# A change to a kernel

A Trainium2 kernel in raw Bass. Each change is traced through the code before it is run; then its result is given, and at the end why.

## The inputs

From the reference program:

~~~python
kernel_name = 'mk_prb_d1_jaxref_r8_15db8b'
_drawn_inputs = setup_inputs
def setup_inputs(seed: int=0):
    np.random.seed(seed)
    _w = jnp.asarray
    def _L0_attn_setup():
        import jax, jax.numpy as jnp
        import numpy as np
        B, S, D, H = (4, 256, 128, 16)
        DK = D // H
        def apply_rope(x, pos, inv_freq):
            sincos = pos[:, :, None].astype(jnp.float32) * inv_freq
            sin = jnp.repeat(jnp.sin(sincos), 2, axis=-1)[:, None]
            cos = jnp.repeat(jnp.cos(sincos), 2, axis=-1)[:, None]
            x_rot = jnp.stack([-x[..., 1::2], x[..., ::2]], axis=-1).reshape(x.shape)
            return x * cos + x_rot * sin
        key = jax.random.key(seed)
        ks = jax.random.split(key, 5)
        scale = 1.0 / np.sqrt(D)
        x = jax.random.normal(ks[0], (B, S, D), dtype=jnp.float32)
        W_q = jax.random.normal(ks[1], (D, D), dtype=jnp.float32) * scale
        W_k = jax.random.normal(ks[2], (D, D), dtype=jnp.float32) * scale
        W_v = jax.random.normal(ks[3], (D, D), dtype=jnp.float32) * scale
        W_o = jax.random.normal(ks[4], (D, D), dtype=jnp.float32) * scale
        return {'x': x, 'W_q': W_q, 'W_k': W_k, 'W_v': W_v, 'W_o': W_o}
    _L0_attn_in = _L0_attn_setup()
    def _L0_ffn_setup():
        import jax, jax.numpy as jnp
        import numpy as np
        E, K, D, F = (8, 2, 128, 512)
        EPS = 1e-06
        B, S = (2, 128)
        key = jax.random.key(seed)
        ks = jax.random.split(key, 6)
        s_in = 1.0 / np.sqrt(D)
        s_mid = 1.0 / np.sqrt(F)
        return {'x': jax.random.normal(ks[0], (B, S, D), dtype=jnp.float32), 'Wg': jax.random.normal(ks[1], (D, E), dtype=jnp.float32) * s_in, 'gamma': jnp.ones((E, D), dtype=jnp.float32), 'beta': jnp.zeros((E, D), dtype=jnp.float32), 'W1': jax.random.normal(ks[2], (E, D, F), dtype=jnp.float32) * s_in, 'b1': jnp.zeros((E, F), dtype=jnp.float32), 'W2': jax.random.normal(ks[3], (E, F, D), dtype=jnp.float32) * s_mid, 'b2': jnp.zeros((E, D), dtype=jnp.float32)}
    _L0_ffn_in = _L0_ffn_setup()
    _d = {'L0_attn_x': _L0_attn_in['x'], 'L0_attn_W_q': _L0_attn_in['W_q'], 'L0_attn_W_k': _L0_attn_in['W_k'], 'L0_attn_W_v': _L0_attn_in['W_v'], 'L0_attn_W_o': _L0_attn_in['W_o'], 'L0_ffn_Wg': _L0_ffn_in['Wg'], 'L0_ffn_gamma': _L0_ffn_in['gamma'], 'L0_ffn_beta': _L0_ffn_in['beta'], 'L0_ffn_W1': _L0_ffn_in['W1'], 'L0_ffn_b1': _L0_ffn_in['b1'], 'L0_ffn_W2': _L0_ffn_in['W2'], 'L0_ffn_b2': _L0_ffn_in['b2']}
    _x0 = _d['L0_attn_x']
    _d['L0_attn_x'] = jax.random.normal(jax.random.fold_in(jax.random.key(seed), 1), (4, 1024, 128), dtype=_x0.dtype)
    del _x0
    return _d
def setup_inputs(seed=0):
    import zlib
    import numpy as np
    out = dict(_drawn_inputs(seed))
    spreads = {'L0_ffn_gamma': (1.0, 0.2),
     'L0_ffn_beta': (0.0, 0.316),
     'L0_ffn_b1': (0.0, 0.319),
     'L0_ffn_b2': (0.0, 0.1)}
    factors = {}
    for name, (base, spread) in spreads.items():
        noise = np.random.default_rng([zlib.crc32(name.encode()), seed]).standard_normal(out[name].shape)
        drawn = base * np.exp(spread * noise) if base else spread * noise
        out[name] = jnp.asarray(drawn.astype(out[name].dtype))
    for name, factor in factors.items():
        out[name] = (out[name] * factor).astype(out[name].dtype)
    return out
~~~

## The kernel

This version passes the check below. Parts that the changes do not touch are left out, as marked.

~~~python
import math
from contextlib import ExitStack
import numpy as np
import concourse.bass as bass
from concourse import mybir
F32 = mybir.dt.float32
BF16 = mybir.dt.bfloat16
I32 = mybir.dt.int32
U32 = mybir.dt.uint32
ALU = mybir.AluOpType
ACT = mybir.ActivationFunctionType
AX = mybir.AxisListType
P = 128
B, S, D = 4, 1024, 128
H, DK = 16, 8
E, F = 8, 512
T = B * S // P
TB = S // P
CH = 512
PAIRS = B * H // 2
PB = PAIRS // B
PARTS = 3
ROWS = PARTS * PARTS * DK
KR = ROWS + PARTS
LOADS = 2 * PARTS * PARTS
KB = S // P
FC = F // P
SLOT_TILES = 72
BODY = 6
W_LEN = F + F + FC + 2 + D
W2_AT, B1_AT, GA_AT, BE_AT, B2_AT = F, 2 * F, 2 * F + FC, 2 * F + FC + 1, 2 * F + FC + 2
SCALE = 1.0 / math.sqrt(DK)
SAFE = 60.0
MID = 8
ITERS = PAIRS // 2
def build(nc, x_d, wq_d, wk_d, wv_d, wo_d, wg_d, gamma_d, beta_d, w1_d, b1_d, w2_d, b2_d, cos_d, sin_d, const_d,
          out_d):
    ctx = ExitStack()
    with ctx:
        def sb(name, shape, dt=F32):
            return ctx.enter_context(nc.sbuf_tensor(name, shape, dt))
        def sem(name):
            return ctx.enter_context(nc.semaphore(name))
        parts_d = [nc.dram_tensor(f"parts_{s}", [PARTS, PAIRS, 2 * DK, S], BF16, kind="Internal").ap()
                   for s in "qk"]
        xs_d = nc.dram_tensor("slot_in", [(SLOT_TILES + 1) * P, D], F32, kind="Internal").ap()
        ys_d = nc.dram_tensor("slot_out", [SLOT_TILES * P, D], F32, kind="Internal").ap()
# ... lines 48 to 53 left out
        ring = sb("ring", [P, 8, CH])
        prod_c = [ring[:, k, :] for k in range(4)]
        prod_s = [ring[:, 4 + k, :] for k in range(4)]
        probs = [ring[:, 2 * k:2 * k + 2, :] for k in range(4)]
        work = sb("work", [P, 3 * PARTS * CH // 2])
        part = work[:, :].bitcast(BF16).rearrange("p (k i c) -> p k i c", k=3, i=PARTS)
        cos = sb("cos", [P, S])
        sin = sb("sin", [P, S])
        const = sb("const", [P, 4 * P])
        ident, before = const[:, 0:P], const[:, P:2 * P]
        same_head = const[:, 2 * P:3 * P]
        iota_e, iota_t = const[:, 3 * P:3 * P + E], const[:, 3 * P + E:3 * P + E + SLOT_TILES + 1]
        ones = sb("ones", [P, P])
        wr = sb("wr", [P, 4, D])
        wT = sb("wT", [P, 4, D])
        wvg = sb("wvg", [P, D + E])
        woT = sb("woT", [P, D])
        rows = sb("rows", [P, D])
        w_all = sb("w_all", [P, E, W_LEN])
        w_tile = [sb(f"w_tile{k}", [P, W_LEN]) for k in range(3)]
        qs = [sb(f"qs{k}", [P, 2, S], BF16) for k in range(2)]
        ks = [sb(f"ks{k}", [P, 2, S], BF16) for k in range(2)]
        v_aug = [sb(f"v_aug{k}", [P, KB, 2, 32]) for k in range(2)]
        acc_s = sb("acc_s", [P, CH])
        rec = sb("rec", [P, 4, 4])
        stats = sb("stats", [P, T, 6])
# ... lines 80 to 87 left out
        exp_s = sb("exp_s", [P, 4, E])
        exp_i = sb("exp_i", [P, 2, E], I32)
        slot_f = sb("slot_f", [P, 2, T])
        slot = sb("slot", [P, 2, T], U32)
        owner_f = sb("owner_f", [1, 2, SLOT_TILES + 1])
        owner = sb("owner", [1, SLOT_TILES + 1], I32)
        peak = sb("peak", [P, 2, 2 * B])
        peak2 = sb("peak2", [P, 4, B])
        flag_f = sb("flag_f", [1, 2, 1])
        flag = sb("flag", [1, 1], I32)
        tiles = [work[:, k * P:(k + 1) * P] for k in range(3 * PARTS * CH // 2 // P)]
        xt, xsT, ys, oT, fin = tiles[0:3], tiles[3:5], tiles[5:7], tiles[7:9], tiles[0:4]
        hT = [work[:, (9 + FC * k) * P:(9 + FC * (k + 1)) * P].rearrange("p (c n) -> p c n", c=FC) for k in range(2)]
        mx = sb("mx", [P, 2 * TB])
        mrow = wr[0:2 * TB, 0:3, :]
        mpart = sb("mpart", [2 * TB, PARTS, P], BF16)
        sc = [ctx.enter_context(nc.psum_tensor(f"sc{k}", [P, 2 * CH], F32)) for k in range(3)]
        acc = [ctx.enter_context(nc.psum_tensor(f"acc{k}", [P, CH], F32)) for k in range(2)]
        x_in = [sem(f"x_in{b}") for b in range(B)]
        w_in, rows_in, const_in, rope_in, gate_in, exp_in = (
            sem(n) for n in ("w_in", "rows_in", "const_in", "rope_in", "gate_in", "exp_in"))
# ... lines 109 to 112 left out
        xtr, xtr_out, proj, rope_out, v_mm, v_out = (sem(n) for n in
                                                     ("xtr", "xtr_out", "proj", "rope_out", "v_mm", "v_out"))
        rope_sum, hi_ok, mid_in, mid_ok, lo_ok = (sem(n) for n in
                                                            ("rope_sum", "hi_ok", "mid_in", "mid_ok", "lo_ok"))
        part_out = [sem(f"part_out{k}") for k in range(3)]
        gap_ok, gate_exp, pick_ok, rank_mm, slot_ok, owner_ok = (sem(n) for n in
                                                                 ("gap_ok", "gate_exp", "pick_ok", "rank_mm",
                                                                  "slot_ok", "owner_ok"))
        bound_in, bound_mm, bound_ok, bound_tr, flag_ok = (sem(n) for n in
                                                           ("bound_in", "bound_mm", "bound_ok", "bound_tr",
                                                            "flag_ok"))
        base_ok = sem("base_ok")
        qk_in = [sem(f"qk_in{k}") for k in range(2)]
        v_ok, s_mm, e_ok, pv_mm, acc_ok, acc_tr, norm_ok = (sem(n) for n in
                                                                   ("v_ok", "s_mm", "e_ok", "pv_mm",
                                                                    "acc_ok", "acc_tr", "norm_ok"))
        m_mm, m_red, m_tr, m_split, m_in, m_chain, m_seen, rec_ok = (sem(n) for n in
# ... lines 130 to 138 left out
        block = ctx.enter_context(nc.Block())
        def wait(eng, s, value):
            if not isinstance(value, int) or value > 0:
                eng.wait_ge(s, value)
        def steps():
            return [(4 * b + 2 * c + s, b, c, s) for b in range(B) for c in range(2) for s in range(2)]
        def token_tile(batch, half, c):
            return batch * TB + half * (TB // 2) + c
        @block.sync
        def _(sp):
            for b in range(B):
                sp.dma_start(x[:, b * TB:(b + 1) * TB, :],
                             x_d[b].rearrange("(t p) d -> p t d", p=P)).then_inc(x_in[b], 16)
            sp.dma_start(cos[:, :], cos_d).then_inc(rope_in, 16)
            sp.dma_start(sin[:, :], sin_d).then_inc(rope_in, 16)
            for e in range(E):
                sp.dma_start(w_all[:, e, 0:F], w1_d[e]).then_inc(exp_in, 16)
                sp.dma_start(w_all[:, e, W2_AT:W2_AT + F].rearrange("p (c d) -> p c d", c=FC),
                             w2_d[e].rearrange("(c p) d -> p c d", p=P)).then_inc(exp_in, 16)
                sp.dma_start(w_all[:, e, B2_AT:B2_AT + D], b2_d[e:e + 1, :].to_broadcast([P, D])).then_inc(exp_in, 16)
            for n, b, c, s in steps():
                sp.wait_ge(lo_ok, n + 1)
                for i in range(PARTS):
                    dst = parts_d[s][i, b * PB:(b + 1) * PB, :, c * CH:(c + 1) * CH]
                    sp.dma_start(dst.rearrange("a r t -> (a r) t"), part[:, n % 3, i, :]).then_inc(part_out[n % 3], 16)
            def load_pair(p, k):
                wait(sp, s_mm, 16 * (p - 1))
                for side, dst in ((0, qs[k]), (1, ks[k])):
                    for i in range(PARTS):
                        for j in range(PARTS):
                            r = (PARTS * i + j) * DK
                            src = parts_d[side][(i, j)[side], bass.ds(p, 1), :, :]
                            src = src.rearrange("o (a d) t -> (o d) a t", a=2)
                            sp.dma_start(dst[r:r + DK, :, :], src).then_inc(qk_in[k], 16)
            for k in range(3):
                sp.wait_ge(part_out[k], 16 * PARTS * len(steps()[k::3]))
            sp.wait_ge(stack_ok, 1)
            load_pair(0, 0)
            load_pair(1, 1)
# ... lines 178 to 180 left out
            def tile_io(i, j):
                t = BODY * i + j
                wait(sp, xt_tr, t)
                sp.dma_start(xt[(j + 2) % 3], xs_d[bass.ds((t + 2) * P, P), :]).then_inc(xt_in[(j + 2) % 3], 16)
            def tile_store(i, j):
                t = BODY * i + j
                sp.wait_ge(y_ok, t + 1)
                sp.dma_start(ys_d[bass.ds(t * P, P), :], ys[j % 2]).then_inc(y_out[j % 2], 16)
            sp.wait_ge(scattered, 16 * 2 * T)
            for t in range(2):
                sp.dma_start(xt[t], xs_d[t * P:(t + 1) * P, :]).then_inc(xt_in[t], 16)
            for j in range(BODY):
                tile_io(0, j)
# ... lines 194 to 220 left out
        def _(pool):
# ... lines 222 to 231 left out
            for k in range(2):
                nc.gpsimd.memset(v_aug[k][:, :, :, DK:DK + 1], 1.0).then_inc(v_one, 1)
            for n, b, c, s in steps():
                pool.wait_ge(rope_out, 2 * (n + 1))
                nc.gpsimd.tensor_tensor(prod_c[n % 4], prod_c[n % 4], prod_s[n % 4], ALU.add).then_inc(rope_sum, 1)
            pool.wait_ge(xn_ok, T)
            pool.wait_ge(zeroed, 48)
            for t in range(T):
                nc.gpsimd.tensor_scalar(xh[:, t, :], xn[:, t, :], small[:, 7, t:t + 1], None,
                                        ALU.mult).then_inc(xh_ok, 1)
            pool.wait_ge(slot_ok, 2)
            pool.wait_ge(xh_ok, T)
            for t in range(T):
                for k in range(2):
                    pool.indirect_dma_start(out=xs_d[:, :],
                                            out_offset=bass.IndirectOffsetOnAxis(ap=slot[:, k, t:t + 1], axis=0),
                                            in_=xh[:, t, :], in_offset=None).then_inc(scattered, 16)
            pool.wait_ge(flag_ok, 1)
            fast = pool.value_load(flag[0:1, 0:1], min_val=0, max_val=1)
            def pair_io(p, k):
                wait(pool, pv_mm, 8 * (p - 1))
                nc.gpsimd.tensor_copy(v_aug[k][:, :, :, 0:DK],
                                      v_all[:, bass.ds(p, 1), :, :].rearrange("p o k (a d) -> p (o k) a d", a=2)
                                      ).then_inc(v_ok, 1)
                with pool.If(fast == 0):
                    pool.wait_ge(m_split, p + 1)
                    pool.sem_inc(m_seen)
                    for i in range(PARTS):
                        pool.dma_start(qs[k][ROWS + i:ROWS + i + 1, :, :].rearrange("o a (q c) -> o (a q) c", c=P),
                                       mpart[:, i, :]).then_inc(m_in, 16)
            pool.wait_ge(v_out, 4 * T)
            pool.wait_ge(v_one, 2)
            pair_io(0, 0)
# ... lines 265 to 280 left out
        def _(pe):
            pe.wait_ge(const_in, 16)
            pe.wait_ge(w_in, 64)
            for k in range(4):
                last = nc.tensor.transpose(sc[0][:, k * D:(k + 1) * D], wr[:, k, :], ident)
            last.then_inc(wtr, 1)
            pe.wait_ge(rows_in, 48)
            nc.tensor.transpose(sc[0][:, CH:CH + 48], rows[0:48, :], ident[0:48, 0:48]).then_inc(rtr, 1)
            pe.wait_ge(wtr_out, 6)
            pe.wait_ge(rtr_out, 3)
            pe.wait_ge(gate_in, 16)
            for b in range(B):
                pe.wait_ge(xn_ok, TB * (b + 1))
                wait(pe, xtr_out, b)
                for t in range(TB):
                    last = nc.tensor.transpose(sc[2][:, t * P:(t + 1) * P], xn[:, b * TB + t, :], ident)
                last.then_inc(xtr, 1)
                pe.wait_ge(xtr_out, b + 1)
                for c in range(2):
                    src = xnT[:, b * S + c * CH:b * S + (c + 1) * CH]
                    for s in range(2):
                        n = 4 * b + 2 * c + s
                        wait(pe, rope_out, 2 * (n - 1))
                        for r in range(2):
                            last = nc.tensor.matmul(sc[s][:, r * CH:(r + 1) * CH], wT[:, 2 * s + r, :], src,
                                                    start=True, stop=True)
                        last.then_inc(proj, 1)
                    for g in range(2):
                        q = 4 * b + 2 * c + g
                        wait(pe, v_out, 8 * (q - 1))
                        for u in range(2):
                            t = 2 * q + u
                            last = nc.tensor.matmul(acc[q % 2][:, u * (D + E):(u + 1) * (D + E)],
                                                    xnT[:, t * P:(t + 1) * P], wvg[:, :], start=True, stop=True)
                        last.then_inc(v_mm, 1)
            pe.wait_ge(pick_ok, 1)
            pe.wait_ge(v_out, 4 * T)
            nc.tensor.matmul(acc[0][:, 0:T * E], before, cnt[:, 0, :, :], start=True, stop=True)
            nc.tensor.matmul(acc[0][:, T * E:2 * T * E], ones[:, :], cnt[:, 0, :, :], start=True,
                             stop=True).then_inc(rank_mm, 1)
            pe.wait_ge(bound_in, 1)
            nc.tensor.matmul(acc[1][:, 0:B], same_head, peak2[:, 2, :], start=True, stop=True).then_inc(bound_mm, 1)
            pe.wait_ge(bound_ok, 1)
            nc.tensor.transpose(acc[1][0:1, P:2 * P], peak2[:, 3, 0:1], ident).then_inc(bound_tr, 1)
            pe.wait_ge(flag_ok, 1)
            pe.wait_ge(slot_ok, 2)
            fast = pe.value_load(flag[0:1, 0:1], min_val=0, max_val=1)
            def scores(k, u, a, kb):
                for half in range(2):
                    last = nc.tensor.matmul(sc[u][:, half * CH:(half + 1) * CH], ks[k][0:KR, a, kb * P:(kb + 1) * P],
                                            qs[k][0:KR, a, half * CH:(half + 1) * CH], start=True, stop=True)
                last.then_inc(s_mm, 1)
            def maxima(p, k):
                wait(pe, e_ok, 16 * p)
                for n in range(2 * TB):
                    a, q = n // TB, n % TB
                    if n >= 2:
                        pe.wait_ge(m_red, 16 * p + n - 1)
                    for half in range(2):
                        last = nc.tensor.matmul(sc[n % 2][:, half * CH:(half + 1) * CH],
                                                qs[k][0:ROWS, a, q * P:(q + 1) * P],
                                                ks[k][0:ROWS, a, half * CH:(half + 1) * CH], start=True, stop=True)
                    last.then_inc(m_mm, 1)
                pe.wait_ge(m_red, 16 * (p + 1))
                nc.tensor.transpose(sc[2][0:2 * TB, 0:P], mx[:, :], ident).then_inc(m_tr, 1)
                pe.wait_ge(m_in, 48 * (p + 1))
            def enter_pair(i, k):
                p = 2 * i + k
                pe.wait_ge(qk_in[k], 16 * LOADS * (i + 1))
                with pe.If(fast == 0):
                    maxima(p, k)
            def untangle(p, k):
                pe.wait_ge(acc_ok, p + 1)
                for c in range(4):
                    last = nc.tensor.transpose(acc[k][:, c * P:(c + 1) * P], acc_s[:, c * P:(c + 1) * P], ident)
                last.then_inc(acc_tr, 1)
            def attend(i, first, last_iter):
                for s in range(2 * KB):
# ... lines 359 to 373 left out
                    if kb == 0:
                        pe.wait_ge(v_ok, p + 1)
                        if not (first and k == 0):
                            wait(pe, norm_ok, p - 1)
                    pe.wait_ge(e_ok, 32 * i + 2 * s + 2)
                    for a in range(2):
# ... lines 380 to 393 left out
            def tile_in(i, j):
                pe.wait_ge(xt_in[j % 3], 16 * (BODY // 3 * i + j // 3 + 1))
                nc.tensor.transpose(sc[2][:, (j % 2) * CH:(j % 2) * CH + P], xt[j % 3], ident).then_inc(xt_tr, 1)
            def layer_one(t, j):
                pe.wait_ge(xsT_ok, t + 1)
                for c in range(FC):
                    mm = nc.tensor.matmul(sc[0][:, (j % 2) * CH + c * P:(j % 2) * CH + (c + 1) * P],
                                          w_tile[j % 3][:, c * P:(c + 1) * P], xsT[j % 2],
                                          start=True, stop=True)
                mm.then_inc(h_mm, 1)
            def layer_two(t, j):
                pe.wait_ge(relu_ok, t + 1)
                wait(pe, y_ok, t - 1)
                for c in range(FC):
                    mm = nc.tensor.matmul(sc[1][:, (j % 2) * CH:(j % 2) * CH + D], hT[j % 2][:, c, :],
                                          w_tile[j % 3][:, W2_AT + c * D:W2_AT + (c + 1) * D],
                                          start=(c == 0), stop=(c == FC - 1))
                mm.then_inc(y_mm, 1)
            def expert_body(i, first):
                for j in range(BODY):
                    t = BODY * i + j
                    tile_in(i, j + 1)
                    layer_one(t, j)
                    if not (first and j == 0):
                        layer_two(t - 1, j + BODY - 1)
# ... lines 419 to 431 left out
            for t in range(T):
                b, q = t // TB, t % TB
                wait(pe, oT_ok, t - 1)
                nc.tensor.transpose(sc[0][:, (t % 2) * CH:(t % 2) * CH + P], att[:, b, q, :],
                                    ident).then_inc(o_tr, 1)
                if t > 0:
                    project(pe, t - 1, sc, oT, woT, oT_ok, fin_ok, o_mm, nc, wait)
            project(pe, T - 1, sc, oT, woT, oT_ok, fin_ok, o_mm, nc, wait)
        @block.scalar
        def _(act):
            act.dma_start(const[:, :], const_d).then_inc(const_in, 16)
            for k, w in enumerate((wq_d, wk_d, wv_d, wo_d)):
                act.dma_start(wr[:, k, :], w).then_inc(w_in, 16)
            act.dma_start(rows[0:32, :], b1_d.rearrange("e (c p) -> (e c) p", p=P)).then_inc(rows_in, 16)
            act.dma_start(rows[32:40, :], gamma_d).then_inc(rows_in, 16)
            act.dma_start(rows[40:48, :], beta_d).then_inc(rows_in, 16)
            act.dma_start(wvg[:, D:D + E], wg_d).then_inc(gate_in, 16)
            for k in range(2):
                act.wait_ge(ln_var, k + 1)
                nc.scalar.activation(small[:, 9 + k, :], small[:, 3 + 2 * k, :], ACT.Sqrt).then_inc(ln_sqrt, 1)
            def high(n):
                act.wait_ge(rope_sum, n + 1)
                wait(act, part_out[n % 3], 16 * PARTS * (n // 3))
                nc.scalar.copy(part[:, n % 3, 0, :], prod_c[n % 4]).then_inc(hi_ok, 1)
            def middle(n):
                act.wait_ge(mid_in, n + 1)
                nc.scalar.copy(part[:, n % 3, 1, :], prod_c[n % 4]).then_inc(mid_ok, 1)
            def columns(b):
                act.wait_ge(xtr, b + 1)
                nc.scalar.copy(xnT[:, b * S:(b + 1) * S], sc[2][:, :]).then_inc(xtr_out, 1)
            columns(0)
            for b in range(B):
                for c in range(2):
                    for g in range(2):
                        n = 4 * b + 2 * c + g
                        high(n)
                        q = n
                        act.wait_ge(v_mm, q + 1)
                        for u in range(2):
                            t = 2 * q + u
                            src = acc[q % 2][:, u * (D + E):(u + 1) * (D + E)]
                            nc.scalar.copy(v_all[:, b * PB:(b + 1) * PB, t % TB, :],
                                           src[:, 0:D].rearrange("p (a w) -> p a w", a=PB)).then_inc(v_out, 2)
                            nc.scalar.copy(score[:, t, :], src[:, D:D + E]).then_inc(v_out, 2)
                        if c == 1 and g == 1 and b + 1 < B:
                            columns(b + 1)
                        middle(n)
            act.wait_ge(gap_ok, 1)
            nc.scalar.activation(small[:, 1, :], small[:, 0, :], ACT.Exp).then_inc(gate_exp, 1)
            def attend(i):
                for u in range(4 * KB):
                    s = u // 2
                    act.wait_ge(s_mm, 32 * i + u + 1)
                    if u % 2 == 0:
                        wait(act, pv_mm, 16 * i + s - 1)
                    nc.scalar.activation(probs[u % 4], sc[u % 32 % 3][:, :].rearrange("p (h c) -> p h c", h=2),
                                         ACT.Exp, scale=SCALE).then_inc(e_ok, 1)
            act.wait_ge(flag_ok, 1)
            attend(0)
            with act.Fori(1, MID) as i:
                attend(i)
            def exp_unit(i, u):
                act.wait_ge(s_mm, 32 * i + u + 1)
                if u % 2 == 0:
                    wait(act, pv_mm, 16 * i + u // 2 - 1)
                nc.scalar.activation(probs[u % 4], sc[u % 3][:, :].rearrange("p (h c) -> p h c", h=2),
                                     ACT.Exp, scale=SCALE).then_inc(e_ok, 1)
            exp_unit(MID, 0)
            exp_unit(MID, 1)
            def relu(i, j):
                t = BODY * i + j
                act.wait_ge(h_mm, t + 1)
                wait(act, y_mm, t - 1)
                for c in range(FC):
                    a = nc.scalar.activation(hT[j % 2][:, c, :], sc[0][:, (j % 2) * CH + c * P:
                                                                       (j % 2) * CH + (c + 1) * P],
                                             ACT.Relu, bias=w_tile[j % 3][:, B1_AT + c:B1_AT + c + 1])
                a.then_inc(relu_ok, 1)
# ... lines 510 to 518 left out
            for t in range(T):
                act.wait_ge(o_tr, t + 1)
                wait(act, o_mm, t - 1)
                nc.scalar.copy(oT[t % 2], sc[0][:, (t % 2) * CH:(t % 2) * CH + P]).then_inc(oT_ok, 1)
        @block.vector
        def _(v):
            chain = [0]
            def link(ins):
                chain[0] += 1
                ins.then_inc(dve, 1)
                v.wait_ge(dve, chain[0])
            nc.vector.memset(ones[:, :], 1.0)
            for k in range(2):
                nc.vector.memset(qs[k][64:96, :, :], 0.0)
                last = nc.vector.memset(ks[k][64:96, :, :], 1.0)
            last.then_inc(stack_ok, 1)
            for b in range(B):
                v.wait_ge(x_in[b], 16)
# ... lines 537 to 543 left out
            def inverse_root(k, dst):
                val, rec_ = small[:, 2 + 2 * k, :], small[:, 3 + 2 * k, :]
                nc.vector.reciprocal(rec_, val).then_inc(ln_var, 1)
                y0, tmp, y = small[:, 9 + k, :], small[:, 11, :], small[:, dst, :]
                v.wait_ge(ln_sqrt, k + 1)
                link(nc.vector.tensor_tensor(tmp, y0, y0, ALU.mult))
                link(nc.vector.tensor_tensor(tmp, tmp, val, ALU.mult))
                link(nc.vector.tensor_scalar(tmp, tmp, -0.5, 1.5, ALU.mult, ALU.add))
                link(nc.vector.tensor_tensor(y, y0, tmp, ALU.mult))
# ... lines 553 to 560 left out
            for t in range(T):
                nc.vector.tensor_scalar(xn[:, t, :], x[:, t, :], small[:, 6, t:t + 1], small[:, 8, t:t + 1],
                                        ALU.mult, ALU.subtract).then_inc(xn_ok, 1)
            v.wait_ge(wtr, 1)
            ps = sc[0][:, 0:4 * D].rearrange("p (k d) -> p k d", k=4)
# ... lines 566 to 573 left out
            v.wait_ge(rtr, 1)
            nc.vector.tensor_copy(w_all[:, :, B1_AT:B1_AT + FC],
                                  sc[0][:, CH:CH + 32].rearrange("p (e c) -> p e c", e=E)).then_inc(rtr_out, 1)
            nc.vector.tensor_copy(w_all[:, :, GA_AT], sc[0][:, CH + 32:CH + 40]).then_inc(rtr_out, 1)
            nc.vector.tensor_copy(w_all[:, :, BE_AT], sc[0][:, CH + 40:CH + 48]).then_inc(rtr_out, 1)
            v.wait_ge(rope_in, 32)
            def rotate(n, c, s):
                v.wait_ge(proj, n + 1)
                wait(v, lo_ok, n - 3)
                pos = slice(c * CH, (c + 1) * CH)
                nc.vector.tensor_tensor(prod_c[n % 4], sc[s][:, 0:CH], cos[:, pos], ALU.mult).then_inc(rope_out, 1)
                nc.vector.tensor_tensor(prod_s[n % 4], sc[s][:, CH:2 * CH], sin[:, pos], ALU.mult
                                        ).then_inc(rope_out, 1)
            def rest_one(n, b, c, s):
                v.wait_ge(rope_sum, n + 1)
                nc.vector.reduce_max(peak[:, s, 2 * b + c:2 * b + c + 1], prod_c[n % 4], AX.X,
                                     apply_absolute_value=True)
                v.wait_ge(hi_ok, n + 1)
                nc.vector.tensor_tensor(prod_c[n % 4], prod_c[n % 4], part[:, n % 3, 0, :], ALU.subtract
                                        ).then_inc(mid_in, 1)
            def rest_two(n):
                v.wait_ge(mid_ok, n + 1)
                nc.vector.tensor_tensor(part[:, n % 3, 2, :], prod_c[n % 4], part[:, n % 3, 1, :], ALU.subtract
                                        ).then_inc(lo_ok, 1)
            order = steps()
            for n, b, c, s in order:
                rotate(n, c, s)
                if n >= 1:
                    rest_one(*order[n - 1])
                if n >= 2:
                    rest_two(n - 2)
            rest_one(*order[-1])
            rest_two(len(order) - 2)
            rest_two(len(order) - 1)
            v.wait_ge(lo_ok, 4 * B)
            for s in range(2):
                link(nc.vector.reduce_max(peak2[:, s, :], peak[:, s, :].rearrange("p (b c) -> p b c", c=2), AX.X))
            nc.vector.tensor_tensor(peak2[:, 2, :], peak2[:, 0, :], peak2[:, 1, :], ALU.mult).then_inc(bound_in, 1)
            v.wait_ge(v_out, 4 * T)
            for t in range(T):
                last = nc.vector.max(top[:, t, :], score[:, t, :])
            link(last)
            for t in range(T):
                last = nc.vector.max_index(topi[:, t, :], top[:, t, :], score[:, t, :])
# ... lines 618 to 625 left out
            v.wait_ge(gate_exp, 1)
            e, w1, w2, ws = small[:, 1, :], small[:, 2, :], small[:, 3, :], small[:, 4, :]
            link(nc.vector.tensor_scalar(w2, e, 1.0, None, ALU.add))
            link(nc.vector.reciprocal(w1, w2))
            link(nc.vector.tensor_tensor(w2, e, w1, ALU.mult))
            link(nc.vector.tensor_tensor(ws, w1, w2, ALU.add))
            v.wait_ge(bound_mm, 1)
            nc.vector.reduce_max(peak2[:, 3, 0:1], acc[1][:, 0:B], AX.X).then_inc(bound_ok, 1)
            v.wait_ge(bound_tr, 1)
            link(nc.vector.reduce_max(flag_f[:, 0, :], acc[1][0:1, P:2 * P], AX.X))
            link(nc.vector.tensor_scalar(flag_f[:, 1, :], flag_f[:, 0, :], SAFE / SCALE, None, ALU.is_le))
            nc.vector.tensor_copy(flag[:, :], flag_f[:, 1, :]).then_inc(flag_ok, 1)
            v.wait_ge(rank_mm, 1)
            link(nc.vector.tensor_copy(cnt[:, 1, :, :],
                                       acc[0][:, T * E:2 * T * E].rearrange("p (t e) -> p t e", e=E)))
            a, shift = 1, 1
            while shift < T:
# ... lines 643 to 681 left out
            for t in range(T):
                nc.vector.scalar_tensor_tensor(out=x[:, t, :], in0=xn[:, t, :], scalar=small[:, 4, t:t + 1],
                                               in1=x[:, t, :], op0=ALU.mult, op1=ALU.add).then_inc(base_ok, 1)
            v.wait_ge(owner_ok, 1)
            v.wait_ge(flag_ok, 1)
            fast = v.value_load(flag[0:1, 0:1], min_val=0, max_val=1)
            def maxima(p):
                for n in range(2 * TB):
                    v.wait_ge(m_mm, 16 * p + n + 1)
                    nc.vector.reduce_max(mx[:, n:n + 1], sc[n % 2][:, :], AX.X).then_inc(m_red, 1)
                v.wait_ge(m_tr, p + 1)
                wait(v, m_in, 48 * p)
                base = 5 * p
                nc.vector.tensor_scalar(mrow[:, 0, :], sc[2][0:2 * TB, 0:P], -1.0, None, ALU.mult).then_inc(m_chain, 1)
                v.wait_ge(m_chain, base + 1)
                nc.vector.tensor_copy(mpart[:, 0, :], mrow[:, 0, :]).then_inc(m_chain, 1)
# ... lines 698 to 722 left out
            def take(p, k):
                v.wait_ge(pv_mm, 8 * (p + 1))
                nc.vector.tensor_copy(acc_s[:, :], acc[k][:, :]).then_inc(acc_ok, 1)
            def attend(i, first, last_iter):
                for k in range(2):
                    p = 2 * i + k
                    if not (first and k == 0):
                        normalise(p - 1, 1 - k)
                    if not (last_iter and k == 1):
                        with v.If(fast == 0):
                            maxima(p + 1)
                    take(p, k)
# ... lines 735 to 737 left out
            with v.Fori(1, MID) as i:
                attend(i, False, False)
            v.wait_ge(exp_in, 16 * 3 * E)
            def weights(t, j):
                e = v.value_load(owner[0:1, bass.ds(t, 1)], min_val=0, max_val=E - 1)
                wait(v, y_ok, t - 2)
                nc.vector.tensor_copy(w_tile[j % 3][:, :],
                                      w_all[:, bass.ds(e, 1), :].rearrange("p o w -> p (o w)")).then_inc(w_ok, 1)
            def columns(t, j):
                v.wait_ge(xt_tr, t + 1)
                v.wait_ge(w_ok, t + 1)
                wait(v, h_mm, t - 1)
                nc.vector.tensor_scalar(xsT[j % 2], sc[2][:, (j % 2) * CH:(j % 2) * CH + P],
                                        w_tile[j % 3][:, GA_AT:GA_AT + 1], w_tile[j % 3][:, BE_AT:BE_AT + 1],
                                        ALU.mult, ALU.add).then_inc(xsT_ok, 1)
            def rows_out(i, j):
                t = BODY * i + j
                v.wait_ge(y_mm, t + 1)
                wait(v, y_out[j % 2], 16 * (BODY // 2 * i + j // 2))
                nc.vector.tensor_tensor(ys[j % 2], sc[1][:, (j % 2) * CH:(j % 2) * CH + D],
                                        w_tile[j % 3][:, B2_AT:B2_AT + D], ALU.add).then_inc(y_ok, 1)
            def expert_body(i, first):
                for j in range(BODY):
                    t = BODY * i + j
                    weights(t + 1, j + 1)
                    columns(t + 1, j + 1)
                    if not (first and j == 0):
                        rows_out(i, j - 1)
# ... lines 766 to 775 left out
            for t in range(T):
# ... lines 777 to 781 left out
                v.wait_ge(o_mm, t + 1)
                wait(v, fin_out[t % 4], 16 * (t // 4))
                nc.vector.tensor_tensor(fin[t % 4], sc[1][:, (t % 2) * CH:(t % 2) * CH + D], x[:, t, :],
                                        ALU.add).then_inc(fin_ok, 1)
def project(pe, t, sc, oT, woT, oT_ok, fin_ok, o_mm, nc, wait):
    pe.wait_ge(oT_ok, t + 1)
    wait(pe, fin_ok, t - 1)
    nc.tensor.matmul(sc[1][:, (t % 2) * CH:(t % 2) * CH + D], oT[t % 2], woT[:, :], start=True,
                     stop=True).then_inc(o_mm, 1)
def rope_tables():
    inv_freq = (np.float32(1.0) / np.power(np.float32(10000.0), np.arange(0, DK, 2, dtype=np.float32)
                                           / np.float32(DK))).astype(np.float32)
    angle = np.arange(S, dtype=np.float32)[None, :] * np.tile(np.repeat(inv_freq, 2), H)[:, None]
    return np.cos(angle).astype(np.float32), np.sin(angle).astype(np.float32)
def constants():
    c = np.zeros((P, 4 * P), np.float32)
    i = np.arange(P)
    c[:, 0:P] = np.eye(P)
    c[:, P:2 * P] = i[:, None] < i[None, :]
    c[:, 2 * P:3 * P] = (i[:, None] // DK) == (i[None, :] // DK)
    c[:, 3 * P:3 * P + E] = np.arange(E)
    c[:, 3 * P + E:3 * P + E + SLOT_TILES + 1] = np.arange(SLOT_TILES + 1)
    return c
INPUTS = ["L0_attn_x", "L0_attn_W_q", "L0_attn_W_k", "L0_attn_W_v", "L0_attn_W_o", "L0_ffn_Wg", "L0_ffn_gamma",
          "L0_ffn_beta", "L0_ffn_W1", "L0_ffn_b1", "L0_ffn_W2", "L0_ffn_b2"]
def kernel(**inputs):
# ... lines 808 to 811 left out
    cos, sin = rope_tables()
    given = [(n, np.ascontiguousarray(inputs[n])) for n in INPUTS]
    given += [("rope_cos", cos), ("rope_sin", sin), ("shape_constants", constants())]
    for name, a in given:
        arrays[name] = a
        args.append(nc.dram_tensor(name, a.shape, mybir.dt.from_np(a.dtype), kind="ExternalInput").ap())
    args.append(nc.dram_tensor("out", (B, S, D), F32, kind="ExternalOutput").ap())
# ... lines 819 to 821 left out
~~~

## The check

Each version is built for the chip and then run in the instruction-level simulator with its race detector on. The run must end, and the outputs must be finite and agree with the reference within bounds. A version can fail by a data race, a semaphore race, a deadlock, NaN or inf, wrong values, a read of memory that it has not written, or a refusal by the build. The simulator fills memory that was never written with NaN and refuses most reads of bytes that still belong to an earlier tile.

## Change 1, to the kernel above

~~~diff
--- before.py
+++ after.py
@@ -57,11 +57,11 @@
         probs = [ring[:, 2 * k:2 * k + 2, :] for k in range(4)]
         work = sb("work", [P, 3 * PARTS * CH // 2])
         part = work[:, :].bitcast(BF16).rearrange("p (k i c) -> p k i c", k=3, i=PARTS)
-        cos = sb("cos", [P, S])
-        sin = sb("sin", [P, S])
+        tables = sb("tables", [P, 3 * W_LEN])
+        cos, sin = tables[:, 0:S], tables[:, S:2 * S]
         const = sb("const", [P, 4 * P])
         ident, before = const[:, 0:P], const[:, P:2 * P]
-        same_head = const[:, 2 * P:3 * P]
+        head_row = const[:, 2 * P:2 * P + 32]
         iota_e, iota_t = const[:, 3 * P:3 * P + E], const[:, 3 * P + E:3 * P + E + SLOT_TILES + 1]
         ones = sb("ones", [P, P])
         wr = sb("wr", [P, 4, D])
@@ -70,7 +70,7 @@
         woT = sb("woT", [P, D])
         rows = sb("rows", [P, D])
         w_all = sb("w_all", [P, E, W_LEN])
-        w_tile = [sb(f"w_tile{k}", [P, W_LEN]) for k in range(3)]
+        w_tile = [tables[:, k * W_LEN:(k + 1) * W_LEN] for k in range(3)]
         qs = [sb(f"qs{k}", [P, 2, S], BF16) for k in range(2)]
         ks = [sb(f"ks{k}", [P, 2, S], BF16) for k in range(2)]
         v_aug = [sb(f"v_aug{k}", [P, KB, 2, 32]) for k in range(2)]
@@ -91,8 +91,11 @@
         slot = sb("slot", [P, 2, T], U32)
         owner_f = sb("owner_f", [1, 2, SLOT_TILES + 1])
         owner = sb("owner", [1, SLOT_TILES + 1], I32)
-        peak = sb("peak", [P, 2, 2 * B])
-        peak2 = sb("peak2", [P, 4, B])
+        head_of = sb("head_of", [P, 32], BF16)
+        square = [sb(f"square{k}", [P, CH], BF16) for k in range(2)]
+        norms = sb("norms", [P, B])
+        norm_b = sb("norm_b", [B, 3, H])
+        norm_m = sb("norm_m", [B, 1])
         flag_f = sb("flag_f", [1, 2, 1])
         flag = sb("flag", [1, 1], I32)
         tiles = [work[:, k * P:(k + 1) * P] for k in range(3 * PARTS * CH // 2 // P)]
@@ -118,9 +121,9 @@
         gap_ok, gate_exp, pick_ok, rank_mm, slot_ok, owner_ok = (sem(n) for n in
                                                                  ("gap_ok", "gate_exp", "pick_ok", "rank_mm",
                                                                   "slot_ok", "owner_ok"))
-        bound_in, bound_mm, bound_ok, bound_tr, flag_ok = (sem(n) for n in
-                                                           ("bound_in", "bound_mm", "bound_ok", "bound_tr",
-                                                            "flag_ok"))
+        sq_ok, norm_mm, norm_in, bound_tr, bound_ok, bound_tr2, flag_ok, head_ok = (
+            sem(n) for n in ("sq_ok", "norm_mm", "norm_in", "bound_tr", "bound_ok", "bound_tr2", "flag_ok",
+                             "head_ok"))
         base_ok = sem("base_ok")
         qk_in = [sem(f"qk_in{k}") for k in range(2)]
         v_ok, s_mm, e_ok, pv_mm, acc_ok, acc_tr, norm_ok = (sem(n) for n in
@@ -149,8 +152,8 @@
             for b in range(B):
                 sp.dma_start(x[:, b * TB:(b + 1) * TB, :],
                              x_d[b].rearrange("(t p) d -> p t d", p=P)).then_inc(x_in[b], 16)
-            sp.dma_start(cos[:, :], cos_d).then_inc(rope_in, 16)
-            sp.dma_start(sin[:, :], sin_d).then_inc(rope_in, 16)
+            sp.dma_start(cos, cos_d).then_inc(rope_in, 16)
+            sp.dma_start(sin, sin_d).then_inc(rope_in, 16)
             for e in range(E):
                 sp.dma_start(w_all[:, e, 0:F], w1_d[e]).then_inc(exp_in, 16)
                 sp.dma_start(w_all[:, e, W2_AT:W2_AT + F].rearrange("p (c d) -> p c d", c=FC),
@@ -291,7 +294,7 @@
             pe.wait_ge(gate_in, 16)
             for b in range(B):
                 pe.wait_ge(xn_ok, TB * (b + 1))
-                wait(pe, xtr_out, b)
+                wait(pe, norm_in, b)
                 for t in range(TB):
                     last = nc.tensor.transpose(sc[2][:, t * P:(t + 1) * P], xn[:, b * TB + t, :], ident)
                 last.then_inc(xtr, 1)
@@ -313,15 +316,23 @@
                             last = nc.tensor.matmul(acc[q % 2][:, u * (D + E):(u + 1) * (D + E)],
                                                     xnT[:, t * P:(t + 1) * P], wvg[:, :], start=True, stop=True)
                         last.then_inc(v_mm, 1)
+                for c in range(2):
+                    for s in range(2):
+                        pe.wait_ge(head_ok, 1)
+                        pe.wait_ge(sq_ok, 4 * b + 2 * c + s + 1)
+                        j = 2 * s + c
+                        last = nc.tensor.matmul(sc[2][32 * j:32 * j + 32, 0:CH], head_of[:, :],
+                                                square[s][:, :], start=True, stop=True)
+                        last.then_inc(norm_mm, 1)
             pe.wait_ge(pick_ok, 1)
             pe.wait_ge(v_out, 4 * T)
             nc.tensor.matmul(acc[0][:, 0:T * E], before, cnt[:, 0, :, :], start=True, stop=True)
             nc.tensor.matmul(acc[0][:, T * E:2 * T * E], ones[:, :], cnt[:, 0, :, :], start=True,
                              stop=True).then_inc(rank_mm, 1)
-            pe.wait_ge(bound_in, 1)
-            nc.tensor.matmul(acc[1][:, 0:B], same_head, peak2[:, 2, :], start=True, stop=True).then_inc(bound_mm, 1)
+            pe.wait_ge(norm_in, B)
+            nc.tensor.transpose(acc[1][0:B, 0:P], norms[:, :], ident).then_inc(bound_tr, 1)
             pe.wait_ge(bound_ok, 1)
-            nc.tensor.transpose(acc[1][0:1, P:2 * P], peak2[:, 3, 0:1], ident).then_inc(bound_tr, 1)
+            nc.tensor.transpose(acc[1][0:1, P:P + B], norm_m[:, :], ident[0:B, 0:B]).then_inc(bound_tr2, 1)
             pe.wait_ge(flag_ok, 1)
             pe.wait_ge(slot_ok, 2)
             fast = pe.value_load(flag[0:1, 0:1], min_val=0, max_val=1)
@@ -453,6 +464,9 @@
                 act.wait_ge(rope_sum, n + 1)
                 wait(act, part_out[n % 3], 16 * PARTS * (n // 3))
                 nc.scalar.copy(part[:, n % 3, 0, :], prod_c[n % 4]).then_inc(hi_ok, 1)
+            def squares(n):
+                wait(act, norm_mm, n - 1)
+                nc.scalar.activation(square[n % 2][:, :], prod_c[n % 4], ACT.Square).then_inc(sq_ok, 1)
             def middle(n):
                 act.wait_ge(mid_in, n + 1)
                 nc.scalar.copy(part[:, n % 3, 1, :], prod_c[n % 4]).then_inc(mid_ok, 1)
@@ -465,6 +479,7 @@
                     for g in range(2):
                         n = 4 * b + 2 * c + g
                         high(n)
+                        squares(n)
                         q = n
                         act.wait_ge(v_mm, q + 1)
                         for u in range(2):
@@ -577,6 +592,7 @@
             nc.vector.tensor_copy(w_all[:, :, GA_AT], sc[0][:, CH + 32:CH + 40]).then_inc(rtr_out, 1)
             nc.vector.tensor_copy(w_all[:, :, BE_AT], sc[0][:, CH + 40:CH + 48]).then_inc(rtr_out, 1)
             v.wait_ge(rope_in, 32)
+            nc.vector.tensor_copy(head_of[:, :], head_row).then_inc(head_ok, 1)
             def rotate(n, c, s):
                 v.wait_ge(proj, n + 1)
                 wait(v, lo_ok, n - 3)
@@ -586,9 +602,8 @@
                                         ).then_inc(rope_out, 1)
             def rest_one(n, b, c, s):
                 v.wait_ge(rope_sum, n + 1)
-                nc.vector.reduce_max(peak[:, s, 2 * b + c:2 * b + c + 1], prod_c[n % 4], AX.X,
-                                     apply_absolute_value=True)
                 v.wait_ge(hi_ok, n + 1)
+                v.wait_ge(sq_ok, n + 1)
                 nc.vector.tensor_tensor(prod_c[n % 4], prod_c[n % 4], part[:, n % 3, 0, :], ALU.subtract
                                         ).then_inc(mid_in, 1)
             def rest_two(n):
@@ -596,7 +611,12 @@
                 nc.vector.tensor_tensor(part[:, n % 3, 2, :], prod_c[n % 4], part[:, n % 3, 1, :], ALU.subtract
                                         ).then_inc(lo_ok, 1)
             order = steps()
+            def batch_norms(b):
+                v.wait_ge(norm_mm, 4 * (b + 1))
+                nc.vector.reduce_max(norms[:, b:b + 1], sc[2][:, 0:CH], AX.X).then_inc(norm_in, 1)
             for n, b, c, s in order:
+                if n % 4 == 1 and b > 0:
+                    batch_norms(b - 1)
                 rotate(n, c, s)
                 if n >= 1:
                     rest_one(*order[n - 1])
@@ -605,10 +625,7 @@
             rest_one(*order[-1])
             rest_two(len(order) - 2)
             rest_two(len(order) - 1)
-            v.wait_ge(lo_ok, 4 * B)
-            for s in range(2):
-                link(nc.vector.reduce_max(peak2[:, s, :], peak[:, s, :].rearrange("p (b c) -> p b c", c=2), AX.X))
-            nc.vector.tensor_tensor(peak2[:, 2, :], peak2[:, 0, :], peak2[:, 1, :], ALU.mult).then_inc(bound_in, 1)
+            batch_norms(B - 1)
             v.wait_ge(v_out, 4 * T)
             for t in range(T):
                 last = nc.vector.max(top[:, t, :], score[:, t, :])
@@ -629,11 +646,15 @@
             link(nc.vector.reciprocal(w1, w2))
             link(nc.vector.tensor_tensor(w2, e, w1, ALU.mult))
             link(nc.vector.tensor_tensor(ws, w1, w2, ALU.add))
-            v.wait_ge(bound_mm, 1)
-            nc.vector.reduce_max(peak2[:, 3, 0:1], acc[1][:, 0:B], AX.X).then_inc(bound_ok, 1)
             v.wait_ge(bound_tr, 1)
-            link(nc.vector.reduce_max(flag_f[:, 0, :], acc[1][0:1, P:2 * P], AX.X))
-            link(nc.vector.tensor_scalar(flag_f[:, 1, :], flag_f[:, 0, :], SAFE / SCALE, None, ALU.is_le))
+            rows4 = acc[1][0:B, 0:P].rearrange("b (s c h) -> b s c h", s=2, c=2)
+            for k in range(2):
+                link(nc.vector.reduce_max(norm_b[:, k, :], rows4[:, k, :, 0:H].rearrange("b c h -> b h c"), AX.X))
+            link(nc.vector.tensor_tensor(norm_b[:, 2, :], norm_b[:, 0, :], norm_b[:, 1, :], ALU.mult))
+            nc.vector.reduce_max(norm_m[:, :], norm_b[:, 2, :], AX.X).then_inc(bound_ok, 1)
+            v.wait_ge(bound_tr2, 1)
+            link(nc.vector.reduce_max(flag_f[:, 0, :], acc[1][0:1, P:P + B], AX.X))
+            link(nc.vector.tensor_scalar(flag_f[:, 1, :], flag_f[:, 0, :], (SAFE / SCALE) ** 2, None, ALU.is_le))
             nc.vector.tensor_copy(flag[:, :], flag_f[:, 1, :]).then_inc(flag_ok, 1)
             v.wait_ge(rank_mm, 1)
             link(nc.vector.tensor_copy(cnt[:, 1, :, :],
@@ -741,7 +762,7 @@
             def weights(t, j):
                 e = v.value_load(owner[0:1, bass.ds(t, 1)], min_val=0, max_val=E - 1)
                 wait(v, y_ok, t - 2)
-                nc.vector.tensor_copy(w_tile[j % 3][:, :],
+                nc.vector.tensor_copy(w_tile[j % 3],
                                       w_all[:, bass.ds(e, 1), :].rearrange("p o w -> p (o w)")).then_inc(w_ok, 1)
             def columns(t, j):
                 v.wait_ge(xt_tr, t + 1)
@@ -798,7 +819,7 @@
     i = np.arange(P)
     c[:, 0:P] = np.eye(P)
     c[:, P:2 * P] = i[:, None] < i[None, :]
-    c[:, 2 * P:3 * P] = (i[:, None] // DK) == (i[None, :] // DK)
+    c[:, 2 * P:2 * P + H] = (i[:, None] // DK) == np.arange(H)[None, :]
     c[:, 3 * P:3 * P + E] = np.arange(E)
     c[:, 3 * P + E:3 * P + E + SLOT_TILES + 1] = np.arange(SLOT_TILES + 1)
     return c
~~~

### Trace

1. The hunks, in order.
- `cos`, `sin` become columns 0:1024 and 1024:2048 of a new `tables` [P, 3474]. `same_head` becomes `head_row`, 32 columns of `const`.
- `w_tile[k]` becomes a slice of `tables`.
- `peak`, `peak2` go. `head_of`, `square[2]` (BF16), `norms`, `norm_b` and `norm_m` come.
- Semaphores `bound_in`, `bound_mm` go. `sq_ok`, `norm_mm`, `norm_in`, `bound_tr2`, `head_ok` come.
- The sync engine's cos and sin DMAs take the new names.
- PE: the wait before a batch's transposes moves from `xtr_out` to `norm_in`. Four norm matmuls into `sc[2]` close each batch. The bound path now has two transposes into `acc[1]`.
- ACT: `squares(n)` follows `high(n)`.
- Vector: the `head_of` copy; `rest_one` swaps its peak reduction for a wait on `sq_ok`; `batch_norms` reads `sc[2]` and increments `norm_in`; a new flag computation.
- `weights` loses an index on `w_tile`; `constants` writes 16 columns of head membership.

2. Space. Dropping separate cos and sin saves 8192 bytes per partition. W_LEN = 512 + 512 + 4 + 2 + 128 = 1158, so `tables` takes 13896 bytes, exactly what the three tiles took. The additions are about 2.3 KiB, so the total shrinks.

3. Overlay question: can a `w_tile` write destroy cos or sin while rope still needs it? Both are read only by `rotate`, on the vector engine. `weights` runs on that same engine, after the attention loop and its waits. The DMAs into the tables end before `v.wait_ge(rope_in, 32)`. The order holds in the printed lines. Lines 735 to 737 and 766 to 775 are left out.

4. `head_of` source. `head_row` is `const[:, 256:288]`; the constants fill 256:272 with membership and leave zeros up to 288. The vector engine has waited on `wtr`, which PE raised after `const_in` reached 16. The bytes exist by then, and `head_ok` releases PE.

5. Norm matmul operands. `head_of` [128, 32] and `square[s]` [128, 512] are both BF16; the output is `sc[2][32 * j:32 * j + 32, 0:CH]`, starting at partition 0, 64, 32 or 96, 512 fp32 wide, one bank. The Trainium skill's TensorE page gives 0/32/64/96 as the output starts for column tiles. Each matmul is `start=True, stop=True` in its own quadrant, and by the PSUM page the clear covers only the bank and the quadrants written. No group is disturbed.

6. Square buffers, batch 0. `squares(n)` waits `norm_mm` >= n - 1. For n = 2 that is 1: matmul 0, the reader of `square[0]`, is done. For n = 3 it is 2. `rest_one` waits `sq_ok` >= n + 1 before overwriting `prod_c[n % 4]`, so ACT's read there is closed.

7. Does ACT's wait at n = 2 block against PE, whose norm matmuls sit after both halves of the batch?
- PE needs `rope_out` >= 2 for projection 2 and >= 4 for projection 3. Rotations 0 and 1 give these.
- Value matmul q = 2 needs `v_out` >= 8 and q = 3 needs 16. ACT's iterations 0 and 1 give 8 each.
- Neither needs ACT's n = 2. PE then reaches norm matmul 0 (`sq_ok` >= 1) and matmul 1 (`sq_ok` >= 2), releasing squares 2 and 3.
- Matmuls 2 and 3 follow once `sq_ok` is 3 and 4; `high(3)` also needs `part_out[0]` >= 48, supplied after `rest_two(0)` on the vector engine's n = 2 trip.
Batch 0 therefore runs through, ending with `norm_mm` = 4, `proj` = 4, `xtr_out` = 1.

8. Entry to batch 1 on PE. The lines are:
`pe.wait_ge(xn_ok, TB * (b + 1))`, value 16, met early;
`wait(pe, norm_in, b)`, value 1.
The helper waits for any value above 0, so PE stops until `norm_in` is 1. After it come the eight transposes, `xtr` to 2, `pe.wait_ge(xtr_out, b + 1)`, and only then projection n = 4, which raises `proj` from 4 to 5.

9. Who raises `norm_in`? Only `nc.vector.reduce_max(norms[:, b:b + 1], sc[2][:, 0:CH], AX.X).then_inc(norm_in, 1)` in `batch_norms`. The semaphore is new in this diff, so no unchanged left-out line can increment it. The call sits in the step loop:
`if n % 4 == 1 and b > 0:` / `batch_norms(b - 1)` / `rotate(n, c, s)`.
By trip: n = 1 has b = 0, no call. n = 4 has n % 4 = 0, no call. n = 5 has n % 4 = 1 and b = 1, so the first call is here.

10. Can the vector engine reach n = 5? The n = 4 trip begins with `rotate(4, 0, 0)`, whose first line is `v.wait_ge(proj, n + 1)`, value 5. After batch 0, `proj` is 4: four projection pairs, one increment each. The fifth comes only from PE's n = 4, behind step 8's `norm_in` wait. So the vector engine holds at `proj` >= 5 with `batch_norms(0)` still ahead of it, while PE holds at `norm_in` >= 1 with projection 4 ahead of it. Each queue waits in program order, so neither can pass its wait.

11. Is there a way round? Before the change PE waited `xtr_out` >= 1, already raised by ACT's `columns(0)`, so projection 4 did not depend on the vector engine's n = 5 trip. Now it does. ACT joins the stall: at n = 3, `columns(1)` waits `xtr` >= 2, so `middle(3)` is never reached. No timing alters this, since every increment involved is counted.

12. Remaining places, briefly. `norms` columns 0 to 3 are written before `norm_in` reaches 4, and PE waits `norm_in` >= B. The first transpose gives [4, 128], and the `s, c, h` split matches j = 2s + c with 32-wide heads. `norm_m` [4, 1] transposes against `ident[0:4, 0:4]`. Comparing a product of squared norms with `(SAFE / SCALE) ** 2` agrees with the Cauchy-Schwarz bound. `bound_ok` and `bound_tr2` order the `acc[1]` traffic. None of these is reached.

13. Weighing. No printed batch-0 line shows an earlier race or an illegal operand. The cycle between `norm_in` on PE and `proj` on the vector engine is certain on every schedule and is met at the start of batch 1. The forecast is a deadlock with PE, vector and scalar all waiting.

Verdict before the run: it deadlocks (chance of passing: 2 in 100).

### Result

The version deadlocked.

~~~text
DeadlockException: Deadlock detected!
simulate(): machine quiescent with 35 timeline(s) still parked — deadlock:
  core 0 I-1235: parked on SemWait { wait: SyncWait { sync_type: semaphore, id: 148, ant_name: Some("norm_in"), wait_mode: sem_ge_imm, wait_value: Some(1), wait_reg: None }, receive_overhead_ns: 29 }
  core 0 I-3324: parked on SemWait { wait: SyncWait { sync_type: semaphore, id: 126, ant_name: Some("xtr"), wait_mode: sem_ge_imm, wait_value: Some(2), wait_reg: None }, receive_overhead_ns: 8 }
  core 0 I-4376: parked on SemWait { wait: SyncWait { sync_type: semaphore, id: 128, ant_name: Some("proj"), wait_mode: sem_ge_imm, wait_value: Some(5), wait_reg: None }, receive_overhead_ns: 11 }
[cut]
~~~

## Trying a fix

Steps 8 to 10 found it: I-1235 holds PE at `norm_in` 1, I-4376 holds the vector engine at `proj` 5, and I-3324, at `xtr` 2, is ACT's `columns(1)`. `batch_norms(b - 1)` must precede the batch's first `rotate`, at n = 4, 8 and 12.

~~~diff
--- before.py
+++ after.py
@@ -616,5 +616,5 @@
                 nc.vector.reduce_max(norms[:, b:b + 1], sc[2][:, 0:CH], AX.X).then_inc(norm_in, 1)
             for n, b, c, s in order:
-                if n % 4 == 1 and b > 0:
+                if n % 4 == 0 and b > 0:
                     batch_norms(b - 1)
                 rotate(n, c, s)
~~~

On trip n = 4 the vector engine now needs only `norm_mm` 4. Trip 3 ran `rotate(3)` and `rest_one(2)`, which release `middle(2)`, `high(3)` and `squares(3)`, so PE can finish all four norm matmuls. Batches 1 and 2 count the same way, and the last call is unchanged. `norm_in` still guards `sc[2]`. The remaining risk lies in code first reached now: the quadrant outputs, the small transposes and the new flag, none of them run to the end before. Chance of passing: 86 in 100.

The patched version passed the check.

The run confirms that the cycle is gone and that the added norm and flag code completes in the simulator; the patched version was not run on a chip. The forecast was wrong to list the quadrant outputs as first reached now: PE stood at `norm_in` 1, behind batch 0's four norm matmuls, so the failing run had already issued them. Their first reader, `batch_norms(0)`, was new to the patched run. The patch cures the fault. Its "must" holds while the norms stay in `sc[2]`, which the next batch's transposes overwrite. No part of the change is given up: `rotate(4, 0, 0)` already depended on the reduction through `norm_in`. The final `batch_norms(B - 1)` needed no mending.

## Why change 1 failed

The deciding rule comes from the code: each engine executes its waits in order, so an increment that stands behind a wait cannot help to satisfy it. Before the change PE waited at this place on `xtr_out`, which ACT's `columns` had already raised for the batch before, so that wait needed no vector work queued behind the wait for the batch's first projection. The Trainium skill's hang page lists unsatisfiable semaphore waits as a cause of hangs, so a chip would hang too; not run.

The trace in hindsight. Steps 8 to 10 decided it, and step 11 also gave the ACT wait that the message shows. Step 7's count of batch 0 holds as well: it is what lets the moved call find its four norm matmuls finished. Step 3 names its left-out lines, and the verdict does not rest on them. Step 12's bound path was not reached in the failing run; the patched version reached it and passed, which does not show that both values of the flag were tried.

To carry over. When a change makes one engine wait on a newly added semaphore at the top of a loop trip, find the first trip whose code increments it, and check that the incrementing engine's earlier waits do not need work queued behind the new wait.
